# A change to a kernel

A Trainium2 kernel in raw Bass. Each change is traced through the code before it is run; then its result is given, and at the end why.

## The inputs

The reference program's inputs, by name, type and shape:

~~~text
x: float32 [32, 64, 256]
ctx_2048: float32 [32, 64, 256]
mask_BxS2_ik0: int32 [32, 64]
L0_xattn_q_w: float32 [256, 256]
L0_xattn_q_b: float32 [256]
L0_xattn_kv_w: float32 [256, 512]
L0_xattn_kv_b: float32 [512]
L0_xattn_out_w: float32 [256, 256]
L0_xattn_out_b: float32 [256]
L0_xattn_postnorm_w: float32 [256]
L0_xattn_mlp_w1: float32 [256, 1024]
L0_xattn_mlp_b1: float32 [1024]
L0_xattn_mlp_w2: float32 [1024, 256]
L0_xattn_mlp_b2: float32 [256]
L1_xattn_ln1_w: float32 [256]
L1_xattn_ln1_b: float32 [256]
L1_xattn_ln2_w: float32 [256]
L1_xattn_ln2_b: float32 [256]
L1_xattn_maa_x: float32 [256]
L1_xattn_maa_w: float32 [256]
L1_xattn_maa_k: float32 [256]
L1_xattn_maa_v: float32 [256]
L1_xattn_maa_r: float32 [256]
L1_xattn_maa_g: float32 [256]
L1_xattn_maa_w1: float32 [256, 160]
L1_xattn_maa_w2: float32 [5, 32, 256]
L1_xattn_time_decay: float32 [256]
L1_xattn_decay_w1: float32 [256, 64]
L1_xattn_decay_w2: float32 [64, 256]
L1_xattn_faaaa: float32 [32, 8, 1]
L1_xattn_Wr: float32 [256, 256]
L1_xattn_Wk: float32 [256, 256]
L1_xattn_Wv: float32 [256, 256]
L1_xattn_Wg: float32 [256, 256]
L1_xattn_Wo: float32 [256, 256]
L1_xattn_gn_w: float32 [256]
L1_xattn_gn_b: float32 [256]
L1_xattn_fmaa_k: float32 [256]
L1_xattn_fmaa_r: float32 [256]
L1_xattn_fWk: float32 [256, 256]
L1_xattn_fWr: float32 [256, 256]
L1_xattn_fWv: float32 [256, 256]
~~~

## The kernel

This version passes the check below. Parts that the changes do not touch are left out, as marked.

~~~python
from contextlib import ExitStack
import numpy as np
import concourse.bass as bass
from concourse import mybir
B, L, C = 32, 64, 256
KEYS = 2 * L
NH0, DH = 16, 16
NH1, S = 32, 8
F = 4 * C
MAA = 5
DM, DD = 32, 64
P = 128
H = C // P
GB = 4
T = GB * L
TT = T // P
GROUPS = B // GB
R = 4
NS = (GB // 2) * R
FC = F // P
EPS0, EPS1 = 1e-6, 1e-5
MASKED = -1e30
BANK_USES = [
    ["q", "v1", "s1", "s3", "s5", "s7", "out", "m2"],
    ["k0", "s0", "s2", "s4", "s6", "norm", "m3"],
    ["k1", "p0", "p2", "p4", "p5", "p7", "m0", "mlp"],
    ["v0", "p1", "p3", "o0", "p6", "o1", "m1"],
    ["xa", "mix1", "mix4", "decay2", "g", "vr0", "vr3", "vr6", "rstd"],
    ["maa", "mix2", "decay1", "v", "vc", "vr1", "vr4", "vr7", "wo"],
    ["mix0", "mix3", "k", "r", "bonus", "vr2", "vr5", "var"],
    ["y", "xc", "fk", "fr", "fv"],
]
BANK_OF = {use: (b, k, len(uses)) for b, uses in enumerate(BANK_USES) for k, use in enumerate(uses)}
SETUP = 7
def build(nc, io):
    f32, f32r = mybir.dt.float32, mybir.dt.float32r
    bf16, i32 = mybir.dt.bfloat16, mybir.dt.int32
    ALU, ACT, AX = mybir.AluOpType, mybir.ActivationFunctionType, mybir.AxisListType
    mult, add, sub, amax = ALU.mult, ALU.add, ALU.subtract, ALU.max
# ... lines 40 to 45 stand in the diff
        w1 = sb("w1", [P, H, F])
        w2 = sb("w2", [P, FC, C])
        maa_w1 = sb("maa_w1", [P, H, MAA * DM])
        maa_w2 = sb("maa_w2", [P, C])
        maa_w2g = sb("maa_w2g", [DM, C])
        decay_w1 = sb("decay_w1", [P, H, DD])
        decay_w2 = sb("decay_w2", [DD, C])
        wr, wk, wv, wg, wo, fwk, fwr, fwv = (
            sb(n, [P, H, C]) for n in ("wr", "wk", "wv", "wg", "wo", "fwk", "fwr", "fwv"))
        cols = sb("cols", [P, 19, H])
        (QB, KB, POST, LN1W, LN1B, LN2W, LN2B, MAAX, MAA0, TD, U, GNW, GNB, FMK, FMR) = (
            0, 1, 2, 3, 4, 5, 6, 7, 8, 13, 14, 15, 16, 17, 18)
        b1 = sb("b1", [P, FC])
        rows = sb("rows", [P, 3, C])
        VB, OB, B2 = 0, 1, 2
# ... lines 61 to 69 left out
        power = sb("power", [P, TT])
        ones = sb("ones", [P, P], bf16)
        mask_i = sb("mask_i", [P, GB, L], i32)
        mask = sb("mask", [P, GB, KEYS], bf16)
        s0 = sb("s0", [P, GROUPS, S, H * GB])
        edge = sb("edge", [P, GROUPS, 2, H * GB])
# ... lines 76 to 82 stand in the diff
        nmax = sb("nmax", [P, NS, 4])
        den = sb("den", [P, NS, 4])
        rden = sb("rden", [P, NS, 4])
        prob = sb("prob", [P, 4, 4, KEYS])
        prob_T = sb("prob_T", [P, GB // 2, R, 4, P])
        att_T = sb("att_T", [P, H, T])
        nrm, res = (prob[:, i, :, :].rearrange("p j (a c) -> p (j a) c", a=1).rearrange(
# ... lines 90 to 104 stand in the diff
        th, thg = sb("th", [P, T]), sb("thg", [DM, T])
        mixed = sb("mixed", [P, MAA, H, T])
        d1 = sb("d1", [DD, T])
        w_sh = sb("w_sh", [P, H, GB, L])
        k1, r1 = sb("k1", [P, H, GB, L]), sb("r1", [P, H, GB, L])
        v_hi, v_lo = sb("v_hi", [P, H * T], f32r), sb("v_lo", [P, H * T], f32r)
        gate = sb("gate", [P, H, T])
        ew = gate[:, :, :].rearrange("p h (b l) -> p h b l", l=L)
# ... lines 113 to 116 left out
        rs = sb("rs", [P, NR, H * T])
        yc = sb("yc", [P, H, T])
        sq = ruk
# ... lines 120 to 125 stand in the diff
        bank_full = [sem(f"bank_full{b}") for b in range(8)]
        bank_free = [sem(f"bank_free{b}") for b in range(8)]
        def psum(use):
            return bank[BANK_OF[use][0]]
        def first(g):
            return isinstance(g, int) and g == 0
        def full(eng, use, g):
            b, k, n = BANK_OF[use]
            eng.wait_ge(bank_full[b], g * n + (k + 1))
        def room(eng, use, g):
            b, k, n = BANK_OF[use]
            if not first(g) or k:
                eng.wait_ge(bank_free[b], g * n + k)
        def taken(eng, use, g):
            b, k, n = BANK_OF[use]
            eng.wait_ge(bank_free[b], g * n + (k + 1))
        def filled(ins, use):
            ins.then_inc(bank_full[BANK_OF[use][0]], 1)
        def freed(ins, use):
            ins.then_inc(bank_free[BANK_OF[use][0]], 1)
        l0_w, l1_w, small_w = sem("l0_w"), sem("l1_w"), sem("small_w")
        mask_in, mask_done = sem("mask_in"), sem("mask_done")
        h_in, x_in, out_done = sem("h_in"), sem("x_in"), sem("out_done")
        setup = sem("setup")
        nmax_done = sem("nmax_done")
        rden_done = sem("rden_done")
# ... lines 152 to 160 stand in the diff
        sq_done, newton_done, gwide_done, z2_done, z_done = sem("sq_done"), sem("newton_done"), sem("gwide_done"), sem("z2_done"), sem("z_done")
        vhi_done, l1_const = sem("vhi_done"), sem("l1_const")
        xkr_done, kk_done, o_done = sem("xkr_done"), sem("kk_done"), sem("o_done")
        def seqs(ap):
            return ap.rearrange("p (a l) -> p a l", l=L)
        blk = ctx.enter_context(nc.Block())
        L0_LOADS = [(q_w, "q_w"), (k_w, "k_w"), (v_w, "v_w")]
        L0_LATER = [(ident, "ident"), (out_w, "out_w"), (w1, "w1"), (w2, "w2")]
        SMALL = [(b1, "b1"), (rows, "rows"), (cols, "cols"), (parity, "parity")]
        L1_LOADS = [(maa_w1, "maa_w1"), (maa_w2, "maa_w2"), (maa_w2g, "maa_w2g"), (decay_w1, "decay_w1"),
                    (decay_w2, "decay_w2"), (wr, "wr"), (wk, "wk"), (wv, "wv"), (wg, "wg"), (wo, "wo"),
                    (fwk, "fwk"), (fwr, "fwr"), (fwv, "fwv"), (block, "block"), (mean16, "mean16"), (fold, "fold"),
                    (kv[:, 0:2, :, :].rearrange("p s a l -> p (s a l)"), "rep"),
                    (kv[:, 2, 0:2, :].rearrange("p a l -> p (a l)"), "centre"), (s0, "s0"), (edge, "edge")]
        @blk.sync
        def _(sp):
            def load_h(g):
                if not first(g):
                    full(sp, "v1", g - 1)
                sp.dma_start(h_T[:, :, :, :], io["h_T"][bass.ds(g, 1), :, :].rearrange(
                    "g p (h b k) -> p (g h) b k", h=H, b=GB)).then_inc(h_in, 16)
            def load_mask(g):
                if not first(g):
                    sp.wait_ge(mask_done, g)
                sp.dma_start(mask_i[:, :, :], io["mask"][:, bass.ds(g * GB, GB), :].broadcast_to([P, GB, L])).then_inc(mask_in, 16)
            def load_x(g):
                if not first(g):
                    taken(sp, "out", g - 1)
                sp.dma_start(x_tok[:, :, :], io["x"][bass.ds(g * T, T), :].rearrange(
                    "(t p) c -> p t c", p=P)).then_inc(x_in, 16)
            def store(g):
                sp.wait_ge(o_done, g + 1)
                sp.dma_start(io["out"][bass.ds(g * T, T), :].rearrange("(t p) c -> p t c", p=P),
                             o[:, :, :]).then_inc(out_done, 16)
            for dst, name in L0_LOADS:
                sp.dma_start(dst[:, :, :], io[name]).then_inc(l0_w, 16)
# ... lines 197 to 199 left out
            for dst, name in L0_LATER:
                sp.dma_start(dst[:], io[name]).then_inc(l0_w, 16)
# ... lines 202 to 204 left out
            with sp.Fori(2, GROUPS) as i:
# ... lines 206 to 209 left out
            for g in range(GROUPS - 2, GROUPS):
                store(g)
            sp.wait_ge(out_done, 16 * GROUPS)
        @blk.tensor
        def _(pe):
            mm = nc.tensor.matmul
            def project_T(use, w, x, g):
                room(pe, use, g)
                for m in range(H):
                    for k in range(H):
# ... lines 220 to 234 stand in the diff
                    for h in range(H):
                        last = nc.tensor.transpose(psum(use)[:, h * T + t * P:h * T + (t + 1) * P],
                                                   x[:, t, h * P:(h + 1) * P], ident[:, :])
                filled(last, use)
            def q_proj(g):
                pe.wait_ge(h_in, g * 16 + 16)
                room(pe, "q", g)
                for m in range(H):
                    for k in range(H):
# ... lines 244 to 264 stand in the diff
                    taken(pe, "q", g)
                    taken(pe, "k0", g)
                    taken(pe, "k1", g)
                    pe.wait_ge(mask_done, g + 1)
                room(pe, f"s{n}", g)
                out = psum(f"s{n}")
                for j in range(4):
                    b, h = 2 * bp + j // 2, j % 2
                    mm(out[:, j * P:(j + 1) * P], q_T[32 * r:32 * r + 32, h, b, :, :],
                       k_T[32 * r:32 * r + 32, h, b, :], start=j == 0, stop=False, skip_group_check=True)
                filled(mm(out[:, :], ones[32 * r:32 * r + 1, :], mask[32 * r:32 * r + 1, 2 * bp:2 * bp + 2, :]
                          .unsqueeze(2).broadcast_to([1, 2, H, KEYS]), start=False, stop=True,
                          skip_group_check=True), f"s{n}")
            def turn_probs(n, g):
                pe.wait_ge(prob_done, g * NS + n + 1)
                room(pe, f"p{n}", g)
# ... lines 281 to 298 left out
            def out_proj(g):
                taken(pe, "o1", g)
                project_tok("out", att_T, out_w, g)
            def turn_norm(g):
                pe.wait_ge(nrm_done, g + 1)
                turn("norm", nrm, g)
            def mlp_up(n, g):
                if n == 0:
                    taken(pe, "norm", g)
                room(pe, f"m{n}", g)
                for j in range(2):
                    c = (2 * n + j) * P
                    for k in range(H):
                        last = mm(psum(f"m{n}")[:, j * T:(j + 1) * T], w1[:, k, c:c + P], n_T[:, k, :],
                                  start=k == 0, stop=k == H - 1)
# ... lines 314 to 324 stand in the diff
                room(pe, "maa", g)
                for k in range(H):
                    mm(psum("maa")[:, 0:T], maa_w1[:, k, 0:P], xx[:, k, :], start=k == 0, stop=k == H - 1)
                for k in range(H):
                    last = mm(psum("maa")[0:DM, T:2 * T], maa_w1[:, k, P:P + DM], xx[:, k, :],
                              start=k == 0, stop=k == H - 1)
                filled(last, "maa")
            def mix(f, g):
                if f == 0:
                    taken(pe, "maa", g)
                room(pe, f"mix{f}", g)
# ... lines 336 to 379 left out
            def variance(g):
# ... lines 381 to 383 left out
                for t in range(TT):
                    for h in range(H):
                        c = (t * H + h) * n
                        last = mm(psum("var")[:, c:c + n], sq[:, h, t * P:(t + 1) * P], mean16[:, :],
                                  start=True, stop=True)
                filled(last, "var")
            def turn_rstd(g):
                pe.wait_ge(gwide_done, g + 1)
                room(pe, "rstd", g)
                for t in range(TT):
                    for h in range(H):
                        last = nc.tensor.transpose(psum("rstd")[:, h * T + t * P:h * T + (t + 1) * P],
                                                   g_wide[:, t, h * P:(h + 1) * P], ident[:, :])
                filled(last, "rstd")
            def w_out(g):
# ... lines 399 to 405 stand in the diff
                project_T("fk", fwk, xk2, g)
            def ffn_value(g):
                pe.wait_ge(kk_done, g + 1)
# ... lines 409 to 427 stand in the diff
                    if a and n == R + 3: attend(0, g0)
                if b: bonus_sum(g1); v_rep(0, g1); v_rep(1, g1)
                if a: attend(1, g0)
                if b: v_rep(2, g1)
                if a: out_proj(g0)
                for t in range(S):
# ... lines 434 to 446 stand in the diff
            pe.wait_ge(l1_w, 16 * len(L1_LOADS))
            pe.wait_ge(l1_const, 2)
            both(1, 0, None)
            with pe.Fori(2, GROUPS) as i:
                both(i, i - 1, i - 2)
            both(None, GROUPS - 1, GROUPS - 2)
            both(None, None, GROUPS - 1)
        @blk.scalar
        def _(act):
            fn = nc.scalar.activation
            def q_out(g):
                full(act, "q", g)
                for h in range(H):
                    for par in range(2):
# ... lines 461 to 471 stand in the diff
                    last = fn(prob[:, n % 4, j, :], psum(f"s{n}")[:, j * P:(j + 1) * P], ACT.Exp,
# ... lines 473 to 478 stand in the diff
            def squares(g):
                taken(act, "out", g)
                for t in range(TT):
                    last = fn(nrm[:, t, :], res[:, t, :], ACT.Square, accum_out=ss[:, t:t + 1])
                last.then_inc(ss_done, 1)
            def norm_T(g):
                full(act, "norm", g)
                for h in range(H):
                    last = fn(n_T[:, h, :], psum("norm")[:, h * T:(h + 1) * T], ACT.Identity,
                              scale=cols[:, POST, h:h + 1])
                freed(last, "norm")
            def gelu(n, g):
                full(act, f"m{n}", g)
                for j in range(2):
                    c = 2 * n + j
                    last = fn(hid[:, c, :], psum(f"m{n}")[:, j * T:(j + 1) * T], ACT.Gelu_apprx_tanh,
                              bias=b1[:, c:c + 1])
# ... lines 496 to 503 left out
            def decays(g):
                full(act, "decay2", g)
                for h in range(H):
                    last = fn(ew[:, h, :, :], seqs(psum("decay2")[:, h * T:(h + 1) * T]), ACT.Exp,
                              bias=cols[:, TD, h:h + 1])
                freed(last, "decay2")
                taken(act, "decay2", g)
                fn(w_sh[:, :, :, 1:L].rearrange("p h b l -> p (h b) l"),
                   ew[:, :, :, 0:L - 1].rearrange("p h b l -> p (h b) l"), ACT.Exp, scale=-1.0).then_inc(w_done, 1)
# ... lines 513 to 515 left out
            def v_high(g):
                full(act, "v", g)
                fn(v_hi[:, :], psum("v")[:, :], ACT.Copy).then_inc(vhi_done, 1)
            def gate_tanh(g):
                full(act, "g", g)
                act.wait_ge(w_done, g + 1)
                fn(gate[:, :, :], psum("g")[:, :], ACT.Tanh, scale=0.5).then_inc(tg_done, 1)
            def y_square(g):
                taken(act, "y", g)
                fn(sq[:, :, :], yc[:, :, :], ACT.Square).then_inc(sq_done, 1)
            def relu_square(g):
                full(act, "fk", g)
                freed(fn(kk[:, :, :], psum("fk")[:, :], ACT.Relu), "fk")
                taken(act, "fk", g)
                fn(kk[:, :, :], kk[:, :, :], ACT.Square).then_inc(kk_done, 1)
            def recept_tanh(g):
                full(act, "fr", g)
# ... lines 533 to 543 stand in the diff
                    if b and n == 7: keep("r", r1[:, :, :, :], g1)
                    if b and n == 8: gate_tanh(g1); keep("vc", v_c[:, :], g1)
                    if a and n >= 3 and n % 2: probs_T(n - 3, g0)
                if a: squares(g0); norm_T(g0)
                if a:
                    for n in range(FC // 2): gelu(n, g0)
                if b: y_square(g1)
            for dst, name in SMALL:
                act.dma_start(dst[:], io[name]).then_inc(small_w, 16)
            for dst, name in L1_LOADS:
                act.dma_start(dst[:], io[name]).then_inc(l1_w, 16)
            act.wait_ge(small_w, 16 * len(SMALL))
            act.wait_ge(setup, SETUP)
            both(0, None, None)
            both(1, 0, None)
            with act.Fori(2, GROUPS) as i:
                both(i, i - 1, i - 2)
            both(None, GROUPS - 1, GROUPS - 2)
            both(None, None, GROUPS - 1)
# ... lines 563 to 574 stand in the diff
            def normalise(n, g):
                pool.wait_ge(rden_done, g * NS + n + 1)
                p = prob[:, n % 4, :, :]
                tt(p, p, rden[:, n, :].unsqueeze(2).broadcast_to([P, 4, KEYS]), mult).then_inc(prob_done, 1)
            def rms_power(g):
# ... lines 580 to 587 stand in the diff
                nc.gpsimd.tensor_copy(kv[:, :, :, 0], s0[:, bass.ds(g, 1), :, :].rearrange(
                    "p g s a -> p (g s) a")).then_inc(s0_done, 1)
            def add_xa(f, g):
                taken(pool, f"mix{f}", g)
                m = mixed[:, f, :, :].rearrange("p h (b l) -> p (h b) l", l=L)
                tt(m, m, xa[:, :, :, 1:L + 1].rearrange("p h b l -> p (h b) l"), add).then_inc(mixed_done, 1)
            def read_state(t, g):
                if t == 0:
                    taken(pool, "r", g)
# ... lines 597 to 606 stand in the diff
                if b: read_state(0, g1); read_state(1, g1); read_state(2, g1)
# ... lines 608 to 624 stand in the diff
            def v_out(g):
                for n in range(2):
                    full(dve, f"v{n}", g)
                    for j in range(2):
                        last = tt(v_z[:, 2 * n + j, :, 0:4:3, :],
                                  psum(f"v{n}")[:, j * C:(j + 1) * C].rearrange("p (r a d) -> p r a d", a=2, d=DH),
                                  rows[:, VB, :].rearrange("p (r a d) -> p r a d", a=2, d=DH), add)
                    freed(last, f"v{n}")
            def mask_row(g):
                dve.wait_ge(mask_in, g * 16 + 16)
                full(dve, "v1", g)
                ts(mask[:, :, 0:L], mask_i[:, :, :], 0, MASKED, ALU.is_equal, mult).then_inc(mask_done, 1)
            def row_max(n, g):
                full(dve, f"s{n}", g)
                nc.vector.tensor_reduce(nmax[:, n, :], psum(f"s{n}")[:, :].rearrange("p (j k) -> p j k", j=4),
                                        AX.X, amax, negate=True).then_inc(nmax_done, 1)
            def reciprocals(n, g):
                taken(dve, f"s{n}", g)
                nc.vector.reciprocal(rden[:, n, :], den[:, n, :]).then_inc(rden_done, 1)
            def probs_T(n, g):
                full(dve, f"p{n}", g)
                freed(nc.vector.tensor_copy(prob_T[:, n // R, n % R, :, :],
                                            psum(f"p{n}")[:, :].rearrange("p (j q) -> p j q", j=4)), f"p{n}")
            def att_out(bp, g):
                full(dve, f"o{bp}", g)
                freed(nc.vector.tensor_copy(att_T[:, :, bp * P:(bp + 1) * P],
                                            psum(f"o{bp}")[:, 0:H * P].rearrange("p (h q) -> p h q", h=H)), f"o{bp}")
            def residual(use, dst, x, x_done, g):
# ... lines 653 to 659 stand in the diff
            def rms_norm(g):
                dve.wait_ge(rms_done, g + 1)
                taken(dve, "out", g)
                for t in range(TT):
                    last = ts(nrm[:, t, :], res[:, t, :], rms[:, t:t + 1], None, mult)
                last.then_inc(nrm_done, 1)
            def ln_stats(i, x, x_use, g):
# ... lines 667 to 700 stand in the diff
                for h in range(H):
                    last = lerp(xx, xa, sx, MAAX, h)
                last.then_inc(xx_done, 1)
            def mix_m(f, g):
                full(dve, f"mix{f}", g)
                for h in range(H):
                    last = stt(mixed[:, f, h, :], psum(f"mix{f}")[:, h * T:(h + 1) * T], cols[:, MAA0 + f, h:h + 1],
                               sx[:, h, :, :].rearrange("p b l -> p (b l)"), add, mult)
                freed(last, f"mix{f}")
            def v_low(g):
                dve.wait_ge(vhi_done, g + 1)
                freed(tt(v_lo[:, :], psum("v")[:, :], v_hi[:, :].bitcast(f32), sub), "v")
            def gate_out(g):
                dve.wait_ge(tg_done, g + 1)
                freed(stt(gate[:, :, :].rearrange("p h t -> p (h t)"), gate[:, :, :].rearrange("p h t -> p (h t)"),
# ... lines 716 to 722 left out
            def bonus_out(g):
                taken(dve, "vc", g)
                full(dve, "bonus", g)
                freed(tt(bonus[:, :], psum("bonus")[:, :], v_c[:, :], mult), "bonus")
            def scan(t, g):
                full(dve, f"vr{t}", g)
                if t == 0:
                    dve.wait_ge(w_done, g + 1)
                    dve.wait_ge(s0_done, g + 1)
                freed(tt(kv[:, t, :, 1:L], k1[:, :, :, 0:L - 1].rearrange("p h b l -> p (h b) l"),
                         psum(f"vr{t}")[:, :].rearrange("p (a l) -> p a l", l=L)[:, :, 0:L - 1], mult), f"vr{t}")
                if not first(g) or t >= NR:
                    dve.wait_ge(rs_done, g * S + (t - NR + 1 if t >= NR else 0))
                taken(dve, f"vr{t}", g)
                nc.vector.tensor_tensor_scan(state[:, t % NR, :], w_sh[:, :, :, :].rearrange("p h b l -> p (h b l)"),
                                             kv[:, t, :, :].rearrange("p a l -> p (a l)"), 0.0, mult,
                                             add).then_inc(state_done, 1)
# ... lines 740 to 746 left out
            def widen(g):
                taken(dve, "var", g)
                ts(g_rstd[:, :].bitcast(i32), gv[:, :].bitcast(i32), -0.5, float(0x5f3759df), mult,
                   add).then_inc(newton_done, 1)
                for n in range(3):
                    k = g * 10 + 3 * n
                    dve.wait_ge(newton_done, k + 1)
                    tt(g_t[:, :], g_rstd[:, :], g_rstd[:, :], mult).then_inc(newton_done, 1)
# ... lines 755 to 757 left out
                    stt(g_rstd[:, :], g_t[:, :], 1.5, g_rstd[:, :], add, mult).then_inc(newton_done, 1)
                dve.wait_ge(newton_done, g * 10 + 10)
                nc.vector.tensor_copy(g_wide[:, :, :].rearrange("p t (n s) -> p (t n) s", s=S),
                                      g_rstd[:, :].unsqueeze(2).broadcast_to([P, TT * NH1, S])
                                      ).then_inc(gwide_done, 1)
            def group_norm(g):
                full(dve, "rstd", g)
                freed(tt(z[:, :, :].rearrange("p h t -> p (h t)"), psum("rstd")[:, :],
                         yc[:, :, :].rearrange("p h t -> p (h t)"), mult), "rstd")
                taken(dve, "rstd", g)
                for h in range(H):
                    last = ts(z[:, h, :], z[:, h, :], gn_half[:, 0, h:h + 1], gn_half[:, 1, h:h + 1], mult, add)
                last.then_inc(z2_done, 1)
                dve.wait_ge(z2_done, g + 1)
                taken(dve, "g", g)
                tt(z[:, :, :], z[:, :, :], gate[:, :, :], mult).then_inc(z_done, 1)
# ... lines 774 to 780 stand in the diff
                taken(dve, "fr", g)
                freed(stt(tr[:, :, :].rearrange("p t c -> p (t c)"), tr[:, :, :].rearrange("p t c -> p (t c)"), 1.0,
                          psum("fv")[:, :], add, mult), "fv")
                if not first(g):
# ... lines 785 to 813 stand in the diff
                if a: rms_norm(g0)
                if b:
                    for t in range(5, S): scan(t, g1)
# ... lines 817 to 832 stand in the diff
            nc.vector.memset(ones[:, :], 1.0).then_inc(setup, 1)
            nc.vector.memset(power[:, :], -0.5).then_inc(setup, 1)
            dve.wait_ge(small_w, 16 * len(SMALL))
            ts(gn_half[:, :, :], cols[:, GNW:GNB + 1, :], 0.5, None, mult).then_inc(setup, 1)
            for par in range(2):
# ... lines 838 to 853 stand in the diff
    at = (p[None, :] % S == np.arange(S)[:, None]).astype(np.float32)
    return {
# ... lines 856 to 863 left out
def kernel(**inputs):
# ... lines 865 to 875 left out
    h_T = h.reshape(GROUPS, GB, KEYS, H, P).transpose(0, 4, 3, 1, 2)
# ... lines 877 to 880 left out
    edge = ctx[:, 0:2, :].reshape(GROUPS, GB, 2, H, P).transpose(4, 0, 2, 3, 1)
# ... lines 882 to 909 left out
~~~

## The check

Each version is built for the chip and then run in the instruction-level simulator with its race detector on. The run must end, and the outputs must be finite and agree with the reference within bounds. A version can fail by a data race, a semaphore race, a deadlock, NaN or inf, wrong values, a read of memory that it has not written, or a refusal by the build. The simulator fills memory that was never written with NaN and refuses most reads of bytes that still belong to an earlier tile.

## Change 1, to the kernel above

~~~diff
--- before.py
+++ after.py
@@ -40,6 +40,8 @@
     with ExitStack() as ctx:
         def sb(name, shape, dt=f32):
             return ctx.enter_context(nc.sbuf_tensor(name, shape, dt))
+        def seqs_of_halves(t):
+            return t[:, :, :].rearrange("p h (b l) -> p h b l", l=L)
         def sem(name):
             return ctx.enter_context(nc.semaphore(name))
         q_w, k_w, v_w, out_w = (sb(n, [P, H, C]) for n in ("q_w", "k_w", "v_w", "out_w"))
@@ -76,7 +78,8 @@
         kv = sb("kv", [P, S, H * GB, L])
         h_T = sb("h_T", [P, H, GB, KEYS])
         x_tok = sb("x_tok", [P, TT, C])
-        x_ob, x_b2 = x_tok, sb("x_b2", [P, TT, C])
+        x_ob = x_tok
+        x1 = sb("x1", [P, 2, TT, C])
         q_T = sb("q_T", [P, H, GB, 2, L])
         k_T = sb("k_T", [P, H, GB, KEYS])
         v_z = sb("v_z", [P, GB, H * R, 4, DH])
@@ -90,15 +93,14 @@
             "p (t m) c -> p t (m c)", t=TT) for i in (0, 1))
         n_T = prob[:, 2, :, :].rearrange("p (h m) c -> p h (m c)", h=H)
         ss, ssm, rms = sb("ss", [P, TT]), sb("ssm", [P, TT]), sb("rms", [P, TT])
-        hid = sb("hid", [P, FC, T])
-        x1 = sb("x1", [P, TT, C])
+        hid = prob_T[:, :, :, :, :].rearrange("p b r j q -> p (b r j q)").rearrange("p (c t) -> p c t", t=T)
         x2 = sb("x2", [P, TT, C])
         stats = sb("stats", [P, 2, TT, 6])
         carrier = sb("carrier", [1, 1])
         mv = sb("mv", [P, 2, TT, 2])
         vare, rstd = sb("vare", [P, 2, TT]), sb("rstd_ln", [P, 2, TT])
         xh, xh2 = sb("xh", [P, TT, C]), sb("xh2", [P, TT, C])
-        xa = sb("xa", [P, H, GB, L + 1])
+        xa, xc = sb("xa", [P, H, GB, L + 1]), sb("xc", [P, H, GB, L + 1])
         g_wide = xh
         sx = sb("sx", [P, H, GB, L])
         xx = sb("xx", [P, H, T])
@@ -120,6 +122,7 @@
         gv, g_rstd, g_t = (sb(n, [P, TT * NH1]) for n in ("gv", "g_rstd", "g_t"))
         z = sb("z", [P, H, T])
         xk2, xr2 = sb("xk2", [P, H, T]), sb("xr2", [P, H, T])
+        sc = seqs_of_halves(xr2)
         kk = z
         tr, o = xh2, sb("o", [P, TT, C])
         bank = [ctx.enter_context(nc.psum_tensor(f"bank{b}", [P, 512], f32)) for b in range(8)]
@@ -152,9 +155,9 @@
         prob_done = sem("prob_done")
         xob_done, xb2_done = sem("xob_done"), sem("xb2_done")
         ss_done, ssm_done, rms_done, nrm_done = sem("ss_done"), sem("ssm_done"), sem("rms_done"), sem("nrm_done")
-        stat_done, mv_done = sem("stat_done"), sem("mv_done")
-        vare_done, rstd_done, xh_done = sem("vare_done"), sem("rstd_done"), sem("xh_done")
-        edge_done, sx_done, xx_done = sem("edge_done"), sem("sx_done"), sem("xx_done")
+        stat_done, mv_done, vare_done, rstd_done, xh_done, edge_done, sx_done = (
+            [sem(f"{n}{i + 1}_done") for i in range(2)] for n in ("stat", "mv", "vare", "rstd", "xh", "edge", "sx"))
+        xx_done = sem("xx_done")
         mixed_done = sem("mixed_done")
         w_done, tg_done, ruk_done = sem("w_done"), sem("tg_done"), sem("ruk_done")
         s0_done, state_done, rs_done = sem("s0_done"), sem("state_done"), sem("rs_done")
@@ -220,15 +223,13 @@
                         last = mm(psum(use)[:, m * T:(m + 1) * T], w[:, k, m * P:(m + 1) * P], x[:, k, :],
                                   start=k == 0, stop=k == H - 1)
                 filled(last, use)
-            def project_tok(use, x, w, g, chunks=H, tiles=range(TT)):
-                if tiles[0] == 0:
-                    room(pe, use, g)
-                for t in tiles:
-                    for k in range(chunks):
+            def project_tok(use, x, w, g):
+                room(pe, use, g)
+                for t in range(TT):
+                    for k in range(H):
                         last = mm(psum(use)[:, t * C:(t + 1) * C], x[:, k, t * P:(t + 1) * P], w[:, k, :],
-                                  start=k == 0, stop=k == chunks - 1)
-                if tiles[-1] == TT - 1:
-                    filled(last, use)
+                                  start=k == 0, stop=k == H - 1)
+                filled(last, use)
             def turn(use, x, g):
                 room(pe, use, g)
                 for t in range(TT):
@@ -244,21 +245,19 @@
                         last = mm(psum("q")[:, m * T:(m + 1) * T], q_w[:, k, m * P:(m + 1) * P],
                                   h_T[:, k, :, L:KEYS], start=k == 0, stop=k == H - 1)
                 filled(last, "q")
-            def k_proj(g):
-                for m in range(H):
-                    room(pe, f"k{m}", g)
+            def k_proj(m, g):
+                room(pe, f"k{m}", g)
+                for k in range(H):
+                    last = mm(psum(f"k{m}")[:, :], k_w[:, k, m * P:(m + 1) * P], h_T[:, k, :, :],
+                              start=k == 0, stop=k == H - 1)
+                filled(last, f"k{m}")
+            def v_proj(n, g):
+                room(pe, f"v{n}", g)
+                for j in range(2):
                     for k in range(H):
-                        last = mm(psum(f"k{m}")[:, :], k_w[:, k, m * P:(m + 1) * P], h_T[:, k, :, :],
+                        last = mm(psum(f"v{n}")[:, j * C:(j + 1) * C], h_T[:, k, 2 * n + j, :], v_w[:, k, :],
                                   start=k == 0, stop=k == H - 1)
-                    filled(last, f"k{m}")
-            def v_proj(g):
-                for n in range(2):
-                    room(pe, f"v{n}", g)
-                    for j in range(2):
-                        for k in range(H):
-                            last = mm(psum(f"v{n}")[:, j * C:(j + 1) * C], h_T[:, k, 2 * n + j, :], v_w[:, k, :],
-                                      start=k == 0, stop=k == H - 1)
-                    filled(last, f"v{n}")
+                filled(last, f"v{n}")
             def scores(n, g):
                 bp, r = n // R, n % R
                 if n == 0:
@@ -314,11 +313,16 @@
                 filled(last, f"m{n}")
             def mlp_down(t, g):
                 if t == 0:
-                    for n in range(FC // 2):
-                        taken(pe, f"m{n}", g)
-                project_tok("mlp", hid, w2, g, FC, [t])
+                    room(pe, "mlp", g)
+                for k in range(FC):
+                    if t == 0 and k % 2 == 0:
+                        taken(pe, f"m{k // 2}", g)
+                    last = mm(psum("mlp")[:, t * C:(t + 1) * C], hid[:, k, t * P:(t + 1) * P], w2[:, k, :],
+                              start=k == 0, stop=k == FC - 1)
+                if t == TT - 1:
+                    filled(last, "mlp")
             def turn_xa(g):
-                pe.wait_ge(xh_done, g * 2 + 1)
+                pe.wait_ge(xh_done[0], g + 1)
                 turn("xa", xh, g)
             def maa(g):
                 pe.wait_ge(xx_done, g + 1)
@@ -399,7 +403,7 @@
                 pe.wait_ge(z_done, g + 1)
                 project_tok("wo", z, wo, g)
             def turn_xc(g):
-                pe.wait_ge(xh_done, g * 2 + 2)
+                pe.wait_ge(xh_done[1], g + 1)
                 turn("xc", xh2, g)
             def ffn_key(g):
                 pe.wait_ge(xkr_done, g + 1)
@@ -409,19 +413,22 @@
                 project_tok("fv", kk, fwv, g)
             def both(g0, g1, g2):
                 a, b, c = (g is not None for g in (g0, g1, g2))
-                if a: q_proj(g0); k_proj(g0)
-                if c: turn_xc(g2)
-                if a: v_proj(g0)
+                if a: q_proj(g0); k_proj(0, g0)
+                if c: w_out(g2)
+                if a: v_proj(0, g0)
                 if b: turn_xa(g1)
-                if c: ffn_key(g2); project_tok("fr", xr2, fwr, g2)
+                if a: v_proj(1, g0); k_proj(1, g0)
                 if b: maa(g1)
-                if c: ffn_value(g2)
                 for n in range(NS + 3):
                     if a and n < NS: scores(n, g0)
                     if b and n < MAA: mix(n, g1)
+                    if c and n == 1: turn_xc(g2)
+                    if c and n == 3: ffn_key(g2)
                     if b and n == 4: decay1(g1)
+                    if c and n == 4: project_tok("fr", xr2, fwr, g2)
                     if b and n == 5: proj("v", 2, wv, g1)
                     if b and n == 6: proj("k", 1, wk, g1); decay2(g1)
+                    if c and n == 7: ffn_value(g2)
                     if b and n == 7: proj("r", 3, wr, g1)
                     if b and n == 8: proj("g", 4, wg, g1); v_centred(g1)
                     if a and n >= 3: turn_probs(n - 3, g0)
@@ -434,13 +441,13 @@
                     if b:
                         y_sum(t, g1)
                         if t + 3 < S: v_rep(t + 3, g1)
-                    if a and t == 2: turn_norm(g0)
-                    if a and t >= 4: mlp_up(t - 4, g0)
+                    if a and t == 3: turn_norm(g0)
+                    if a and 4 <= t < 7: mlp_up(t - 4, g0)
+                    if a and t == 6: mlp_up(3, g0)
+                if a: mlp_down(0, g0)
                 if b: variance(g1)
-                if a: mlp_down(0, g0)
+                if a: mlp_down(1, g0)
                 if b: turn_rstd(g1)
-                if a: mlp_down(1, g0)
-                if b: w_out(g1)
             pe.wait_ge(l0_w, 16 * (len(L0_LOADS) + len(L0_LATER)))
             pe.wait_ge(setup, SETUP)
             both(0, None, None)
@@ -461,11 +468,10 @@
                         last = fn(q_T[:, h, :, par, :], seqs(psum("q")[:, h * T:(h + 1) * T]), ACT.Identity,
                                   bias=q_bias[:, h, par:par + 1], scale=parity[:, par:par + 1])
                 freed(last, "q")
-            def k_out(g):
-                for m in range(H):
-                    full(act, f"k{m}", g)
-                    freed(fn(k_T[:, m, :, :], psum(f"k{m}")[:, :].rearrange("p (b k) -> p b k", b=GB),
-                             ACT.Identity, bias=cols[:, KB, m:m + 1]), f"k{m}")
+            def k_out(m, g):
+                full(act, f"k{m}", g)
+                freed(fn(k_T[:, m, :, :], psum(f"k{m}")[:, :].rearrange("p (b k) -> p b k", b=GB),
+                         ACT.Identity, bias=cols[:, KB, m:m + 1]), f"k{m}")
             def exps(n, g):
                 act.wait_ge(nmax_done, g * NS + n + 1)
                 for j in range(4):
@@ -473,6 +479,8 @@
                               bias=nmax[:, n, j:j + 1], accum_out=den[:, n, j:j + 1])
                 freed(last, f"s{n}")
             def probs_T(n, g):
+                if n == 0 and not first(g):
+                    full(act, "mlp", g - 1)
                 full(act, f"p{n}", g)
                 freed(fn(prob_T[:, n // R, n % R, :, :], psum(f"p{n}")[:, :].rearrange("p (j q) -> p j q", j=4),
                          ACT.Copy), f"p{n}")
@@ -533,11 +541,12 @@
                 freed(fn(tr[:, :, :], psum("fr")[:, :], ACT.Tanh, scale=0.5), "fr")
             def both(g0, g1, g2):
                 a, b, c = (g is not None for g in (g0, g1, g2))
-                if a: q_out(g0); k_out(g0)
-                if c: relu_square(g2); recept_tanh(g2)
+                if a: q_out(g0); k_out(0, g0); k_out(1, g0)
                 if b: maa_tanh(g1)
                 for n in range(NS + 3):
                     if a and n < NS: exps(n, g0)
+                    if c and n == 3: relu_square(g2)
+                    if c and n == 4: recept_tanh(g2)
                     if b and n == 4: decay_tanh(g1)
                     if b and n == 5: v_high(g1)
                     if b and n == 6: keep("k", k1[:, :, :, :], g1); decays(g1)
@@ -563,12 +572,12 @@
         @blk.gpsimd
         def _(pool):
             tt = nc.gpsimd.tensor_tensor
-            def residuals(g):
+            def residuals(g, par):
                 pool.wait_ge(x_in, g * 16 + 16)
-                if not first(g):
-                    taken(pool, "mlp", g - 1)
-                for dst, row, done in ((x_b2, B2, xb2_done), (x_ob, OB, xob_done)):
-                    tt(dst[:, :, :], x_tok[:, :, :], rows[:, row, :].unsqueeze(1).broadcast_to([P, TT, C]),
+                if not (isinstance(g, int) and g < 2):
+                    taken(pool, "wo", g - 2)
+                for dst, row, done in ((x1[:, par, :, :], B2, xb2_done), (x_ob[:, :, :], OB, xob_done)):
+                    tt(dst, x_tok[:, :, :], rows[:, row, :].unsqueeze(1).broadcast_to([P, TT, C]),
                        add).then_inc(done, 1)
                     if row == B2:
                         pool.wait_ge(xb2_done, g + 1)
@@ -580,8 +589,8 @@
                 pool.wait_ge(ssm_done, g + 1)
                 tt(rms[:, :], ssm[:, :], power[:, :], ALU.pow).then_inc(rms_done, 1)
             def ln_power(i, g):
-                pool.wait_ge(vare_done, g * 2 + i + 1)
-                tt(rstd[:, i, :], vare[:, i, :], power[:, :], ALU.pow).then_inc(rstd_done, 1)
+                pool.wait_ge(vare_done[i], g + 1)
+                tt(rstd[:, i, :], vare[:, i, :], power[:, :], ALU.pow).then_inc(rstd_done[i], 1)
             def first_states(g):
                 if not first(g):
                     pool.wait_ge(state_done, g * S)
@@ -597,10 +606,12 @@
                 pool.wait_ge(state_done, g * S + t + 1)
                 tt(rs[:, t % NR, :], r1[:, :, :, :].rearrange("p h b l -> p (h b l)"), state[:, t % NR, :],
                    mult).then_inc(rs_done, 1)
-            def both(g0, g1, g2):
+            def both(g0, g1, g2, par):
                 a, b = g0 is not None, g1 is not None
-                if b: ln_power(0, g1); first_states(g1)
-                if a: residuals(g0)
+                if b: ln_power(0, g1)
+                if g2 is not None: ln_power(1, g2)
+                if b: first_states(g1)
+                if a: residuals(g0, par)
                 for n in range(NS + 1):
                     if b and n < MAA: add_xa(n, g1)
                     if a and n >= 1: normalise(n - 1, g0)
@@ -608,17 +619,17 @@
                 if a: rms_power(g0)
                 if b:
                     for t in range(3, S): read_state(t, g1)
-                    ln_power(1, g1)
             pool.wait_ge(small_w, 16 * len(SMALL))
             pool.wait_ge(setup, SETUP)
-            both(0, None, None)
+            both(0, None, None, 0)
             pool.wait_ge(l1_w, 16 * len(L1_LOADS))
             pool.wait_ge(l1_const, 2)
-            both(1, 0, None)
-            with pool.Fori(2, GROUPS) as i:
-                both(i, i - 1, i - 2)
-            both(None, GROUPS - 1, GROUPS - 2)
-            both(None, None, GROUPS - 1)
+            both(1, 0, None, 1)
+            with pool.Fori(2, GROUPS, 2) as i:
+                both(i, i - 1, i - 2, 0)
+                both(i + 1, i, i - 1, 1)
+            both(None, GROUPS - 1, GROUPS - 2, 0)
+            both(None, None, GROUPS - 1, 1)
         @blk.vector
         def _(dve):
             tt, ts, stt = nc.vector.tensor_tensor, nc.vector.tensor_scalar, nc.vector.scalar_tensor_tensor
@@ -653,7 +664,7 @@
                 if x_done is not None:
                     dve.wait_ge(x_done, g + 1)
                 full(dve, use, g)
-                freed(tt(dst[:, :, :], psum(use)[:, :].rearrange("p (t c) -> p t c", t=TT), x[:, :, :], add), use)
+                freed(tt(dst, psum(use)[:, :].rearrange("p (t c) -> p t c", t=TT), x, add), use)
             def rms_mean(g):
                 dve.wait_ge(ss_done, g + 1)
                 ts(ssm[:, :], ss[:, :], 1.0 / C, EPS0, mult, add).then_inc(ssm_done, 1)
@@ -667,34 +678,34 @@
                 taken(dve, x_use, g)
                 for t in range(TT):
                     last = nc.vector.bn_stats(stats[:, i, t, :], x[:, t, :])
-                last.then_inc(stat_done, 1)
-                dve.wait_ge(stat_done, g * 2 + i + 1)
+                last.then_inc(stat_done[i], 1)
+                dve.wait_ge(stat_done[i], g + 1)
                 nc.vector.memset(carrier[:, :], 0.0)
                 for t in range(TT):
                     last = nc.vector.bn_aggr(mv[:, i, t, :], stats[:, i, t, :])
-                last.then_inc(mv_done, 1)
-                dve.wait_ge(mv_done, g * 2 + i + 1)
-                ts(vare[:, i, :], mv[:, i, :, 1], EPS1, None, add).then_inc(vare_done, 1)
+                last.then_inc(mv_done[i], 1)
+                dve.wait_ge(mv_done[i], g + 1)
+                ts(vare[:, i, :], mv[:, i, :, 1], EPS1, None, add).then_inc(vare_done[i], 1)
             def ln_norm(i, x, dst, g):
-                dve.wait_ge(rstd_done, g * 2 + i + 1)
+                dve.wait_ge(rstd_done[i], g + 1)
                 for t in range(TT):
                     last = ts(dst[:, t, :], x[:, t, :], mv[:, i, t, 0:1], rstd[:, i, t:t + 1], sub, mult)
-                last.then_inc(xh_done, 1)
+                last.then_inc(xh_done[i], 1)
             def shifted(i, use, x, d, w, bias, g):
                 full(dve, use, g)
                 nc.vector.tensor_copy(x[:, :, :, 0].rearrange("p h b -> p (h b)"),
                                       edge[:, bass.ds(g, 1), 1 - i, :].rearrange("p g a -> p (g a)")
-                                      ).then_inc(edge_done, 1)
+                                      ).then_inc(edge_done[i], 1)
                 for h in range(H):
                     last = ts(x[:, h, :, 1:L + 1], seqs(psum(use)[:, h * T:(h + 1) * T]), cols[:, w, h:h + 1],
                               cols[:, bias, h:h + 1], mult, add)
                 freed(last, use)
-                dve.wait_ge(edge_done, g * 2 + i + 1)
+                dve.wait_ge(edge_done[i], g + 1)
                 taken(dve, use, g)
                 tt(d[:, :, :, :].rearrange("p h b l -> p (h b) l"),
                    x[:, :, :, 0:L].rearrange("p h b l -> p (h b) l"),
-                   x[:, :, :, 1:L + 1].rearrange("p h b l -> p (h b) l"), sub).then_inc(sx_done, 1)
-                dve.wait_ge(sx_done, g * 2 + i + 1)
+                   x[:, :, :, 1:L + 1].rearrange("p h b l -> p (h b) l"), sub).then_inc(sx_done[i], 1)
+                dve.wait_ge(sx_done[i], g + 1)
             def lerp(dst, x, d, col, h):
                 return stt(seqs(dst[:, h, :]), d[:, h, :, :], cols[:, col, h:h + 1], x[:, h, :, 1:L + 1], mult, add)
             def maa_in(g):
@@ -774,7 +785,7 @@
             def ffn_in(g):
                 for dst, col in ((xk2, FMK), (xr2, FMR)):
                     for h in range(H):
-                        last = lerp(dst, xa, sx, col, h)
+                        last = lerp(dst, xc, sc, col, h)
                 last.then_inc(xkr_done, 1)
             def out(g):
                 full(dve, "fv", g)
@@ -785,29 +796,35 @@
                     dve.wait_ge(out_done, g * 16)
                 taken(dve, "fv", g)
                 stt(o[:, :, :], tr[:, :, :], 0.5, x2[:, :, :], mult, add).then_inc(o_done, 1)
-            def both(g0, g1, g2):
+            def both(g0, g1, g2, par):
                 a, b, c = (g is not None for g in (g0, g1, g2))
                 if c:
-                    shifted(1, "xc", xa, sx, LN2W, LN2B, g2)
-                    ffn_in(g2)
+                    if not first(g2):
+                        dve.wait_ge(o_done, g2)
+                    residual("wo", x2[:, :, :], x1[:, par, :, :], None, g2)
+                if b: ln_norm(0, x1[:, 1 - par, :, :], xh, g1)
+                if c: ln_stats(1, x2, "wo", g2)
                 if b:
-                    ln_norm(0, x1, xh, g1)
                     shifted(0, "xa", xa, sx, LN1W, LN1B, g1)
                     maa_in(g1)
+                if c: ln_norm(1, x2, xh2, g2)
                 if a: v_out(g0); mask_row(g0)
-                if c: out(g2)
                 for n in range(NS + 3):
                     if a and n < NS: row_max(n, g0)
                     if b and n < MAA: mix_m(n, g1)
+                    if c and n == 1:
+                        shifted(1, "xc", xc, sc, LN2W, LN2B, g2)
+                        ffn_in(g2)
                     if a and 1 <= n <= NS: reciprocals(n - 1, g0)
                     if b and n == 5: v_low(g1)
                     if b and n == 8: gate_out(g1); r_u_k(g1)
+                    if c and n == 8: out(g2)
                     if a and n >= 3 and n % 2 == 0: probs_T(n - 3, g0)
                     if a and n == 8: att_out(0, g0)
-                if b: bonus_out(g1); scan(0, g1); scan(1, g1)
+                if b: bonus_out(g1); scan(0, g1)
                 if a: att_out(1, g0)
-                if b: scan(2, g1)
-                if a: residual("out", res, x_ob, xob_done, g0)
+                if b: scan(1, g1); scan(2, g1)
+                if a: residual("out", res, x_ob[:, :, :], xob_done, g0)
                 if b: scan(3, g1)
                 if a: rms_mean(g0)
                 if b: scan(4, g1)
@@ -817,16 +834,9 @@
                     y_out(g1)
                     var_out(g1)
                     widen(g1)
-                    group_norm(g1)
-                    if not first(g1):
-                        dve.wait_ge(o_done, g1)
-                    residual("wo", x2, x1, None, g1)
-                    ln_stats(1, x2, "wo", g1)
-                    ln_norm(1, x2, xh2, g1)
-                if a:
-                    if b: taken(dve, "wo", g1)
-                    residual("mlp", x1, x_b2, xb2_done, g0)
-                    ln_stats(0, x1, "mlp", g0)
+                if a: residual("mlp", x1[:, par, :, :], x1[:, par, :, :], xb2_done, g0)
+                if b: group_norm(g1)
+                if a: ln_stats(0, x1[:, par, :, :], "mlp", g0)
             nc.vector.memset(w_sh[:, :, :, 0], 0.0).then_inc(setup, 1)
             nc.vector.memset(v_z[:, :, :, :, :], 0.0).then_inc(setup, 1)
             nc.vector.memset(mask[:, :, L:KEYS], 0.0).then_inc(setup, 1)
@@ -838,16 +848,17 @@
                 last = ts(q_bias[:, :, par], cols[:, QB, :], parity[:, par:par + 1], None, mult)
             last.then_inc(setup, 1)
             dve.wait_ge(setup, SETUP)
-            both(0, None, None)
+            both(0, None, None, 0)
             dve.wait_ge(l1_w, 16 * len(L1_LOADS))
             nc.vector.tensor_copy(rep[:, :, :], kv[:, 0:2, :, :].rearrange("p s a l -> p (s a l)")
                                   .rearrange("p (t m) -> p t m", t=S)).then_inc(l1_const, 1)
             nc.vector.tensor_copy(centre[:, :], kv[:, 2, 0:2, :].rearrange("p a l -> p (a l)")).then_inc(l1_const, 1)
-            both(1, 0, None)
-            with dve.Fori(2, GROUPS) as i:
-                both(i, i - 1, i - 2)
-            both(None, GROUPS - 1, GROUPS - 2)
-            both(None, None, GROUPS - 1)
+            both(1, 0, None, 1)
+            with dve.Fori(2, GROUPS, 2) as i:
+                both(i, i - 1, i - 2, 0)
+                both(i + 1, i, i - 1, 1)
+            both(None, GROUPS - 1, GROUPS - 2, 0)
+            both(None, None, GROUPS - 1, 1)
 def shape_constants():
     p = np.arange(P)
     same = (p[:, None] // S == p[None, :] // S).astype(np.float32)
~~~

### Trace

Step 1. Hunks in diff order.
- `seqs_of_halves` is added. `x1` becomes [P, 2, TT, C] and `x_b2` goes.
- `hid` becomes a view of `prob_T`. `xc` is a new buffer, and `sc` is a view of `xr2`.
- The semaphores `stat`, `mv`, `vare`, `rstd`, `xh`, `edge` and `sx` are split by LN index.
- PE: `project_tok` is simplified, `k_proj` takes m, `v_proj` takes n, and `mlp_down` waits piecewise. `turn_xa` and `turn_xc` use the split semaphores. In `both`, `w_out` moves a stage later, `k_proj(1)` goes after `v_proj(1)`, the ffn parts are spread over n = 1, 3, 4, 7, and the mlp calls move.
- ACT: `k_out(m)` takes m, `probs_T` gains a wait on "mlp", and the ffn calls move to n = 3, 4.
- Pool: `residuals(g, par)` waits on "wo" of g-2, `ln_power(1)` moves, and the loop steps by 2.
- DVE: `residual` takes sliced operands, `ffn_in` uses `xc` and `sc`, `both` is reordered with `par`, and the loop steps by 2.

Step 2. Does the PE fill order still match `BANK_USES`? Bank 0: q, v1, s1..s7, out, m2 holds. Bank 1: k0, s0.., norm (t=3), m3 (t=6) holds. Bank 2: k1, p0.., m0, mlp holds. Bank 3: v0, p1.., o1, m1 holds. Bank 5: wo(g2), count 9*g2+9, comes before maa(g1) at 9*g1+1, consecutive. Bank 7: xc, fk, fr, fv of g2 come before y(g1). The counts agree.

Step 3. Is the parity of `x1` right? Stage g0=2 has par 0: Pool writes half 0 after `taken(pool, "wo", g - 2)`, which is wo(0), and DVE's residual read half 0 for that. `ln_norm(0, x1[:, 1 - par...])` reads half 1, which is group 1. Stage 3 uses par 1, stage 7 par 1, then (None,7,6) par 0 and (None,None,7) par 1. Every reader meets its own half. The in-place mlp residual waits `xb2_done` and full "mlp".

Step 4. Is `hid` over `prob_T` safe? `prob_T` has 2*4*4*128 = 4096 elements, so the view is [P, 16, 256], of which chunks 0..7 are used. Gelu writes after full m{n}, which PE issues after both attends, and matmuls complete in program order. For the next group ACT waits `full(act, "mlp", g - 1)` before its first `probs_T`. DVE waited full "mlp" in its residual one stage earlier. Both writers are covered.

Step 5. `sc` shares bytes with `xr2`. `ffn_in` writes `xk2` for both h first, then `xr2` elementwise over `sc` of the same h. The next overwrite follows full "xc"(g2), behind fr(g2-1) on PE. `kk` = `z`: ACT's Relu follows full "fk", which PE issues after w_out has read `z`. `group_norm` later follows DVE's `out`, which waited full "fv". `xh2` = `tr`: `dve.wait_ge(o_done, g2)` precedes the rewrite. These hold.

Step 6. Can the new order deadlock? At the stage head PE runs q, k0, wo (needs last stage's `z_done`), v0, xa (needs `xh_done[0]`, set after DVE's wo residual), v1, k1, maa. DVE needs wo, then `rstd_done[0]`, xa, `rstd_done[1]`, then v0 and v1. Pool supplies both powers first. At n=1 PE issues xc after scores(1) and mix(1), and DVE takes them in the same order. At n=3 fk precedes turn_probs(0), and ACT does relu_square before probs_T(0). In the tail, y_sum(3) needs read_state(3), behind rms_power, which needs squares and out_proj, both earlier. mlp_down(1) precedes turn_rstd, and DVE's mlp residual needs nothing from the latter. No cycle appears in the printed lines.

Step 7. `k_proj(1)` moved past `v_proj(1)`: which waits relied on v1 being the last reader of `h_T`? The loader says `if not first(g): full(sp, "v1", g - 1)` and then DMAs into all of `h_T[:, :, :, :]`. Before the change PE ran q, k0, k1, v0, v1, so filled(v1) came after every read of `h_T`. Now the order is `if a: v_proj(1, g0); k_proj(1, g0)`.

For g=0: v1 is bank 0, k=1, so its last matmul raises `bank_full[0]` to 2. `load_h(1)` waits exactly for 0*8+2 = 2. After that increment PE still has two matmuls for k1, each reading `h_T[:, k, :, :]` as moving operand, all 512 columns. Their increment is on `bank_full[2]`, which `load_h` does not consult. The DMA write of `h_T` for group 1 and the k1 reads of group 0 are therefore unordered. Before k1 there is also `room(pe, "k1", g)`, which for g ≥ 1 waits for mlp(g-1) to be freed and can delay the reads further.

Step 8. Could another SP wait order it? `load_mask` waits `mask_done`, set by DVE after full "v1", which does not cover k1. `load_x` waits for "out" of g-1, and out does follow scores, which waited taken "k1". If a `load_x(g)` were issued before `load_h(g)`, the order would exist. The SP call sequence (lines 197 to 209) is left out. `load_h`'s own guard is only v1, and that guard is what the printed code offers for `h_T`. The DMA page of the Trainium skill offers the completion semaphore as the ordering between transfers, and no rule there holds a DMA write back for an engine's pending read.

Step 9. Other moved reads: `mask_i` is still guarded by `mask_done`. `xa` rewritten for g1 follows full "xa", behind last stage's projections on PE. The waits of those projections on `mixed_done` are left out. `edge` and the constants are loaded before stage 1. SBUF grows by x1 and xc but shrinks by the old hid and x_b2, so space is no concern.

Step 10. Weighing: banks, parity, aliases and progress all hold on the printed lines. The one fault is the `h_T` reload released by v1 while k1 has yet to read it. It exists for the first reload already, and a happens-before detector should see it whatever the timing. If the detector were silent, K values of half 1 could be wrong. The forecast is a data race on `h_T`, with the hidden SP order as the only doubt.

Verdict before the run: it fails with a data race (chance of passing: 6 in 100).

### Result

The version failed with a data race.

~~~text
RaceCondition: Single-core race (core 0)
WRITE(h_T) without proper synchronization with prior op READ(h_T) which is PE instruction #15, but this WRITE is only synchronized with PE instructions through #14. The current op is SDMA packets on HWDGE queue of SP (qSPDynamicHW) engines 0,1,2,3,4,5,6,7,8,9,10,11,12,13,14,15 (#10 on engine 0).
Prior Instruction I-140 :  PE Matmult out=[dt.float32@bank2_set:[[512, 128], [1, 512]]] in=[dt.float32@h_T_set:[[1024, 128], [1, 512]], dt.float32@k_w_set+128:[[512, 128], [1, 128]]] start_tensor_calc=True stop_tensor_calc=False tile_size=(128, 128) tile_position=(0, 0) 
Current Instruction I-63 :  SP DMACopy wait:S[bank_full0]>=2 out=[dt.float32@h_T_set:[[1024, 128], [1, 1024]]] in=[dt.float32@in_h_T_set+131072:[[1024, 128], [1, 1024]]] queue=qSPDynamicHW mode=Copy oob_is_err=True cce_op=AluOpType.bypass single_packet=False ant_dge_precooked=True  update:S[h_in]+=16
~~~

## Trying a fix

Step 7 found this. PE instruction #15, Matmult I-140 writing bank2, is the first k1 read of `h_T`; the reload I-63 waits only for `bank_full0` >= 2, the v1 fill at #14. The loader's guard must follow k1, now the last reader; this keeps the new PE order.

~~~diff
--- before.py
+++ after.py
@@ -180,5 +180,5 @@
             def load_h(g):
                 if not first(g):
-                    full(sp, "v1", g - 1)
+                    full(sp, "k1", g - 1)
                 sp.dma_start(h_T[:, :, :, :], io["h_T"][bass.ds(g, 1), :, :].rearrange(
                     "g p (h b k) -> p (g h) b k", h=H, b=GB)).then_inc(h_in, 16)
~~~

The wait becomes `bank_full[2]` >= (g-1)*8 + 1, raised by the last k1 matmul of group g-1. Matmuls complete in order, so q, k0, v0 and v1 reads are covered too. k1 itself waits only for its h_T and the release of the earlier mlp, and no wait ahead of it on PE needs the next `h_T`, so no cycle appears. The mask reload keeps its own guard. The remaining risk is a second fault behind the first race, in the reordered aliases or in left-out lines. Chance of passing: 88 in 100.

The patched version passed the check.

The run confirms that the wait on "k1" ends the race and that no further fault stops this check; the patched version was not run on a chip. The patch cures the fault: the guard now covers the last read of `h_T`. It gives up only the overlap of the reload with the k1 matmuls, which was the race itself, and keeps the whole of the change. Issuing `k_proj(1, g0)` ahead of `v_proj(1, g0)` again would also make v1 the last reader, but it takes back a part of the reorder and was not run.

## Why change 1 failed

A DMA that overwrites a buffer that another engine reads needs a wait that covers that engine's last read. The rule comes from the message and the code. Before the change `v_proj(g0)` came after `k_proj(g0)`, so v1's last matmul followed every read of `h_T`. The skill's SBUF page puts DMA and engines on separate ports, which gives no order, so a chip could also feed new `h_T` bytes to k1; how often is not run.

The trace in hindsight. Step 7 decided it: the threshold 2, the two k1 matmuls left after v1's increment, and their increment on `bank_full[2]` all recount correctly. Its last sentence is false: `room(pe, "k1", g)` cannot delay the reads further. Before v1, `turn_xa` waits for `xh_done[0]`, which DVE's `ln_norm(0, ...)` raises only after its residual has freed mlp(g-1). The race needs no such delay, so the verdict does not rest on that sentence. Step 8 left a doubt over the left-out SP call order, and the message settles it for the reload I-63: no other SP wait ahead of it covers k1. Step 6's tail rested on the unprinted `y_sum`, and step 9 left the `mixed_done` waits open. The patched version differs from the failing one only in the `load_h` wait and passed, so neither stopped the simulator run. The trace named no second fault.

To carry over. When a read of a DMA-loaded buffer is moved, find the reload's wait and check that it still covers the last read in the new issue order, by that reader's own increment or by one that is ordered after it.
